# A change to a kernel

A Trainium2 kernel in raw Bass. Each change is traced through the code before it is run; then its result is given, and at the end why.

## The inputs

From the reference program:

~~~python
kernel_name = 'mk_seq_postln_d1_jaxref_r8_00c926'
~~~

The reference program's inputs, by name, type and shape:

~~~text
L0_attn_src: float32 [4, 1024, 128]
L0_attn_ln1_g: float32 [128]
L0_attn_ln1_b: float32 [128]
L0_attn_ln2_g: float32 [128]
L0_attn_ln2_b: float32 [128]
L0_attn_W1: float32 [128, 512]
L0_attn_b1: float32 [512]
L0_attn_W2: float32 [512, 128]
L0_attn_b2: float32 [128]
L0_ffn_w_q: float32 [128, 2048]
L0_ffn_bn_gamma: float32 [2048]
L0_ffn_bn_beta: float32 [2048]
L0_ffn_keys: float32 [8, 32, 2, 128]
L0_ffn_down_embed: float32 [1024, 128]
L0_ffn_up_embed: float32 [1024, 128]
~~~

## The kernel

This version passes the check below. Parts that the changes do not touch are left out, as marked.

~~~python
from contextlib import ExitStack
import concourse.bass as bass
from concourse import mybir
ALU = mybir.AluOpType
ACT = mybir.ActivationFunctionType
AX_X = mybir.AxisListType.X
F32 = mybir.dt.float32
BF16 = mybir.dt.bfloat16
F16 = mybir.dt.float16
P = 128
HEADS = 16
DH = 8
W = 32
WIN = 3 * W
GROUPS = 4
BLOCKS = P // W
VW = DH + 1
FF = 512
FC = FF // P
PK_HEADS = 8
KEYS = 32
TOPK = 8
EXPERTS = KEYS * KEYS
EC = EXPERTS // P
PH = 2 * PK_HEADS
EPS = 1e-5
TERMS = 4
CANDS = 28
GROUP = KEYS // 4
QB = 3
Q_SPLIT = (slice(0, 3 * QB), slice(3 * QB, PH))
MASKED = -1e30
SLACK = 2.0 ** -21
TABLES = "natural_log_exp_and_others"
def attention_and_product_keys(nc, x, x_wrapped, xT_wrapped, ln1_g, ln1_b, ln2_g, ln2_b, w1, b1, w2, b2, w_q, w_qT,
                               gamma, beta, keysT, downT, up, out):
    tokens = x.shape[0]
    NT = tokens // P
    NQ = NT // 4
    PAIRS = NT // 2
    T = xT_wrapped.shape[1]
    ROWS = 9 * DH
    KEY_COLS = 2 * P + 2 * W
    PART = HEADS * KEY_COLS
    CHUNKS = ((0, 1), (1, 4), (4, 8), (8, 12), (12, 16))
    COLS = [slice(2 * P * lo, 2 * P * (hi - 1) + KEY_COLS) for lo, hi in CHUNKS]
    WIDTH = [cols.stop - cols.start for cols in COLS]
    with ExitStack() as ctx:
        def sb(name, shape, dt=F32):
            return ctx.enter_context(nc.sbuf_tensor(name, shape, dt))
        def sem(name):
            return ctx.enter_context(nc.semaphore(name))
        def two(name, shape, dt=F32):
            return [sb(f"{name}{p}", shape, dt) for p in range(2)]
        def two_sems(name):
            return [sem(f"{name}{p}") for p in range(2)]
        ps = ctx.enter_context(nc.psum_tensor("ps", [P, 8, 512], F32))
        terms = nc.dram_tensor("terms", (PAIRS, 5 * DH, PART), BF16, kind="Internal").ap()
        ident = sb("ident", [P, P])
        ident_bf = sb("ident_bf", [P, P], BF16)
        ones = sb("ones", [P, P])
        zeros = sb("zeros", [P, P + 1], BF16)
        minus_half = sb("minus_half", [P, 16])
        fold4 = sb("fold4", [P, W])
        spread4 = sb("spread4", [W, P])
        band = sb("band", [W, WIN])
        mask = sb("mask", [P, 3 * BLOCKS * WIN], BF16)
        ln1_g_all = sb("ln1_g_all", [P, P])
        ln1_b_all = sb("ln1_b_all", [P, P])
# ... lines 70 to 74 left out
        w2_sb = sb("w2_sb", [P, FC, P])
        wq_sb = sb("wq_sb", [P, PH * P])
        wqT_sb = sb("wqT_sb", [P, PH, P])
        keysT_sb = sb("keysT_sb", [P, PH, KEYS])
# ... lines 79 to 81 left out
        up_sb = sb("up_sb", [P, EC, P])
        xT = sb("xT", [P, W + tokens + W])
        kept = sb("kept", [P, tokens])
        early = sb("early", [P, 4 * EXPERTS])
        prod_flat = sb("prod", [P, PART // 2])
        hid_flat = sb("hid", [P, PART // 2])
        q_flat, k_flat = ([flat[:, 0:PART // 2].bitcast(BF16)[0:ROWS] for flat in flats]
                          for flats in ((early, hid_flat), (xT, prod_flat)))
        q_rows, k_rows = ([flat.rearrange("p (h t) -> p h t", h=HEADS) for flat in flats] for flats in (q_flat, k_flat))
        v_raw = two("v_raw", [WIN, BLOCKS, P])
        v_ones = two("v_ones", [WIN, BLOCKS, HEADS, VW])
        x_tile = two("x_tile", [P, P])
        row_max = two("row_max", [P, GROUPS * BLOCKS])
        SCORES = GROUPS * BLOCKS * WIN
        arena = sb("arena", [P, 4 * SCORES + GROUPS * BLOCKS * P])
        shifted, probs = ([arena[:, (2 * a + p) * SCORES:(2 * a + p + 1) * SCORES].rearrange("p (k c) -> p k c", c=WIN)
                           for p in range(2)] for a in range(2))
        probsT = [arena[0:WIN, 4 * SCORES + g * BLOCKS * P:4 * SCORES + (g + 1) * BLOCKS * P].rearrange(
            "p (b i) -> p b i", b=BLOCKS) for g in range(GROUPS)]
        rdenom = two("rdenom", [P, 8])
        heads_out = two("heads_out", [P, GROUPS, BLOCKS, DH])
        x4 = two("x4", [P, 4, P])
        r1_x1 = sb("r1_x1", [P, 4, 4, P])
        r1 = [r1_x1[:, q] for q in range(2)]
        x1 = [r1_x1[:, 2 + q] for q in range(2)]
        x1_b2 = two("x1_b2", [P, 4, P])
        x_lnb = two("x_lnb", [P, 4, P])
        hidT = hid_flat[:, 0:2048].rearrange("p (c i) -> p c i", c=FC)
        x1T = hid_flat[:, 2048:2560]
        r2 = sb("r2", [P, 4, P])
        y2 = sb("y2", [P, 4, P])
        x3 = two("x3", [P, 4, P + 1])
        last_terms = sb("last_terms", [P, 3 * WIDTH[4] // 2])
        x_f32 = [hid_flat[:, 0:WIDTH[0]]] + [kept[:, sum(WIDTH[1:c]):sum(WIDTH[1:c + 1])] for c in range(1, 5)]
        x_terms = [flat.bitcast(BF16)[:, 0:3 * n].rearrange("p (a t) -> p a t", a=3) for flat, n in zip(
            (hid_flat[:, 512:1024], r1_x1[:].rearrange("p a b c -> p (a b c)"), wq_sb[:],
             wqT_sb[:].rearrange("p a d -> p (a d)"), last_terms[:]), WIDTH)]
        stats = sb("stats", [P, 12, 6])
        moments = sb("moments", [P, 12, 2])
        var_eps = sb("var_eps", [P, 12])
        rstd = sb("rstd", [P, 12])
        second_moment = sb("second_moment", [P, P + 1])
        prod = prod_flat[:, 0:PH * P].rearrange("p (a d) -> p a d", a=PH)
        q_mean = sb("q_mean", [P, PH])
        q_mean2 = sb("q_mean2", [P, PH])
        q_var = sb("q_var", [P, PH])
        q_rstd = sb("q_rstd", [P, PH])
        q_scale = sb("q_scale", [P, PH])
        q_shift = sb("q_shift", [P, PH])
        keys_scaled = sb("keys_scaled", [P, PH, KEYS])
        keys_shifted = sb("keys_shifted", [P, PH, KEYS])
        w_sim = sb("w_sim", [P, PH * KEYS])
        c_rows = sb("c_rows", [P, PH * KEYS], BF16)
        row_heads = sb("row_heads", [P, P], BF16)
        xT_tile = two("xT_tile", [P, P])
        top = two("top", [P, PH, TOPK])
        top_rel = sb("top_rel", [P, PH, TOPK])
        r3 = prod[:, 0:4, :]
        cand = sb("cand", [P, PK_HEADS, CANDS])
        best = two("best", [P, PK_HEADS, TOPK])
# ... lines 142 to 145 left out
        rel_exp = two("rel_exp", [P, PH, KEYS])
        def halves(flat):
            return [flat[:, p * EXPERTS:(p + 1) * EXPERTS] for p in range(2)]
        left = [v.rearrange("p (i h l) -> p i h l", i=KEYS, h=PK_HEADS) for v in halves(wqT_sb[:].rearrange("p a d -> p (a d)"))]
        right = [v.rearrange("p (j h l) -> p j h l", j=KEYS, h=PK_HEADS) for v in halves(wq_sb[:])]
        leftT = [v.rearrange("p (r i s) -> p r s i", i=KEYS, s=2) for v in halves(hidT[:].rearrange("p c i -> p (c i)"))]
        rightT_flat = halves(r1_x1[:].rearrange("p a b c -> p (a b c)"))
        rightT = [v.rearrange("p (r j s) -> p r s j", j=KEYS, s=2) for v in rightT_flat]
        blocks_of = [arena[:, p * 4 * EXPERTS:(p + 1) * 4 * EXPERTS].rearrange("p (q r j s) -> p q r s j", q=4, j=KEYS, s=2)
                     for p in range(2)]
        blocks_flat = [arena[:, p * 4 * EXPERTS:(p + 1) * 4 * EXPERTS].rearrange("p (q x) -> p q x", q=4) for p in range(2)]
        act = [early[:, p * EXPERTS:(p + 1) * EXPERTS] for p in range(2)]
        gated = halves(prod_flat[:])
        out_tile = two("out_tile", [P, P])
        stats4 = sb("stats4", [P, 6])
        mom4 = sb("mom4", [P, 2])
        var4 = sb("var4", [P, 1])
        rstd4 = sb("rstd4", [P, 1])
        shift4 = sb("shift4", [P, 1])
        weights_in = sem("weights_in")
        ident_ready = sem("ident_ready")
        consts_ready = sem("consts_ready")
        band_ready = sem("band_ready")
        band_spread = sem("band_spread")
        mask_ready = sem("mask_ready")
        x4_in = two_sems("x4_in")
        x_f32_in = [sem(f"x_f32_in{c}") for c in range(5)]
        x_high = sem("x_high")
        x_rest = sem("x_rest")
        x_mid = sem("x_mid")
        x_split = sem("x_split")
        terms_out = [sem(f"terms_out{c}") for c in range(5)]
        first_rows_in = two_sems("first_rows_in")
        rows_in = two_sems("rows_in")
        v_in = two_sems("v_in")
        x_in = two_sems("x_in")
        v_ready = sem("v_ready")
        scores_done = sem("scores_done")
        max_done = sem("max_done")
        shift_done = sem("shift_done")
        exp_done = sem("exp_done")
        pt_done = sem("pt_done")
        pt_copied = sem("pt_copied")
        pv_done = sem("pv_done")
        norm_step = sem("norm_step")
        norm_done = sem("norm_done")
        attn_done = sem("attn_done")
        r1_done = sem("r1_done")
        seq = sem("seq")
        r1_staged = sem("r1_staged")
        xlnb_ready = sem("xlnb_ready")
        stat_step = sem("stat_step")
        var_done = sem("var_done")
        rstd_done = sem("rstd_done")
        ln_step = sem("ln_step")
        x1_done = sem("x1_done")
        x1b2_done = sem("x1b2_done")
# ... lines 203 to 227 left out
        blocks_zeroed = sem("blocks_zeroed")
        xT_in = two_sems("xT_in")
        down_done = sem("down_done")
        gelu_done = sem("gelu_done")
# ... lines 232 to 250 left out
        leftT_done = sem("leftT_done")
        blocks_in = two_sems("blocks_in")
        outer_done = sem("outer_done")
        gated_done = sem("gated_done")
# ... lines 255 to 259 left out
        out_ready = sem("out_ready")
        stored = two_sems("stored")
        N_WEIGHTS = 15
        block = ctx.enter_context(nc.Block())
        def need(eng, s, n):
            if not isinstance(n, int) or n > 0:
                eng.wait_ge(s, n)
        def hold(eng):
            eng.sem_inc(seq, 1)
        def over_pairs(eng, n, body):
            body(0, True, False)
            with eng.Fori(1, n - 1) as i:
                body(i, False, False)
            body(n - 1, False, True)
        def bcast(ap, dim, n):
            wide = ap.unsqueeze(dim)
            return wide.broadcast_to([n if d == dim else size for d, size in enumerate(wide.shape)])
        def stretch(ap, n):
            return ap.broadcast_to(list(ap.shape[:-1]) + [n])
        def have(t):
            return not isinstance(t, int) or 0 <= t < NT
        def over_tiles(eng, body):
            for i in (-1, 0, 1):
                body(i)
            with eng.Fori(2, PAIRS - 2) as i:
                body(i)
            for i in (PAIRS - 2, PAIRS - 1, PAIRS):
                body(i)
        def tok(t, n=P):
            return bass.ds(t * P, n)
        @block.sync
        def _(sp):
            for c in range(5):
                sp.dma_start(x_f32[c], xT_wrapped[:, COLS[c]]).then_inc(x_f32_in[c], 16)
            def load_weights():
                row = lambda v: v.rearrange("(a d) -> a d", a=1).broadcast_to([P, P])
                for dst, src in (
                    (ln1_g_all[:], row(ln1_g)), (ln1_b_all[:], row(ln1_b)), (ln2_g_all[:], row(ln2_g)),
                    (ln2_b_all[:], row(ln2_b)), (b2_all[:], row(b2)),
                    (b1_col[:], b1), (w1_sb[:], w1), (w2_sb[:], w2.rearrange("(c p) d -> p c d", p=P)),
                    (wq_sb[:], w_q), (wqT_sb[:], w_qT), (keysT_sb[:], keysT), (gamma_sb[:], gamma), (beta_sb[:], beta),
                    (downT_sb[:], downT), (up_sb[:], up),
                ):
                    sp.dma_start(dst, src).then_inc(weights_in, 16)
            def keep_terms(c):
                sp.wait_ge(x_split, c + 1)
                for i in range(*CHUNKS[c]):
                    src = x_terms[c][:, :, 2 * P * (i - CHUNKS[c][0]):2 * P * (i - CHUNKS[c][0]) + KEY_COLS]
                    for at, n in ((0, 3), (3, 2)):
                        dst = terms[i, DH * at:DH * (at + n)].rearrange("(a c) (h t) -> (c h) a t", a=n, t=KEY_COLS)
                        sp.dma_start(dst, src[:, 0:n]).then_inc(terms_out[c], 16)
            def rows(i, u, landed, heads=slice(0, HEADS)):
                part = slice(heads.start * KEY_COLS, heads.stop * KEY_COLS)
                at = terms[bass.ds(i, 1), 0:1, part]
                for dst, step in ((q_flat[u], 0), (k_flat[u], DH * PART)):
                    sp.dma_start(dst[:, part], bass.AP(at.tensor, at.offset, [[PART, 3 * DH], [step, 3],
                                                                              [1, part.stop - part.start]])
                                 ).then_inc(landed, 16)
            def v_load(t, p):
                need(sp, v_ready, t - 1)
                at = x_wrapped[bass.ds(t * P, WIN), :]
                sp.dma_start(v_raw[p][:], bass.AP(at.tensor, at.offset, [[P, WIN], [W * P, BLOCKS], [1, P]])
                             ).then_inc(v_in[p], 16)
            def x_load(t, p):
                need(sp, r1_done, t - 1)
                sp.dma_start(x_tile[p][:], x[tok(t), :]).then_inc(x_in[p], 16)
            def b1_loads(j, first, last):
                if first:
                    for p in range(2):
                        v_load(p, p)
                        x_load(p, p)
                    keep_terms(0)
                    sp.wait_ge(terms_out[0], 32)
                    for half in range(2):
                        rows(0, 0, first_rows_in[half], slice(8 * half, 8 * half + 8))
                    keep_terms(1)
                    sp.wait_ge(terms_out[1], 96)
                    rows(1, 1, rows_in[1])
                    for p in range(2):
                        v_load(2 + p, p)
                    for c in range(2, 5):
                        keep_terms(c)
                    for c in range(2, 5):
                        sp.wait_ge(terms_out[c], 128)
                    load_weights()
                    for p in range(2):
                        x_load(2 + p, p)
                    return
                for u in range(2):
                    i = 2 * j + u
                    sp.wait_ge(scores_done, 2 * GROUPS * (i - 1))
                    rows(i, u, rows_in[u])
                    for p in range(2):
                        v_load(2 * i + p, p)
                        x_load(2 * i + p, p)
            over_pairs(sp, NQ, b1_loads)
            def b2_loads(i, first, last):
                for q in range(2):
                    n = 2 * i + q
                    need(sp, xlnb_ready, n - 1)
                    sp.dma_start(x4[q][:], x[bass.ds(n * 512, 512), :].rearrange("(a p) d -> p a d", p=P)
                                 ).then_inc(x4_in[q], 16)
            over_pairs(sp, NQ // 2, b2_loads)
            sp.wait_ge(x3T_copied, NQ)
            sp.wait_ge(blocks_zeroed, NQ)
            def x_columns(t, p):
                need(sp, sim_done, t - 1)
                hold(sp)
                sp.dma_start(xT_tile[p][:], xT[:, tok(t)]).then_inc(xT_in[p], 16)
            def fill_blocks(t, p):
                sp.wait_ge(rightT_done, t + 1)
                hold(sp)
                need(sp, outer_done, 2 * (t - 1))
                hold(sp)
                for q in range(4):
                    rows = slice(32 * q, 32 * q + 32)
                    sp.dma_start(blocks_flat[p][rows, q], rightT_flat[p][rows]).then_inc(blocks_in[p], 16)
            def store(t, p):
                sp.wait_ge(out_ready, t + 1)
                hold(sp)
                sp.dma_start(out[tok(t), :], out_tile[p][:]).then_inc(stored[p], 16)
            x_columns(0, 0)
            def d_dma(i):
                for p in range(2):
                    t, o = 2 * i + p, 1 - p
                    if have(t + 3):
                        x_columns(t + 3, o)
                    if have(t - 3):
                        store(t - 3, o)
                    if have(t):
                        fill_blocks(t, p)
            over_tiles(sp, d_dma)
            store(NT - 1, 1)
            for p in range(2):
                sp.wait_ge(stored[p], 16 * PAIRS)
        @block.gpsimd
        def _(pool):
            nc.gpsimd.memset(minus_half[:], -0.5)
            nc.gpsimd.memset(ones[:], 1.0)
            nc.gpsimd.memset(zeros[:], 0.0)
            for q in range(2):
                nc.gpsimd.memset(v_ones[q][:], 1.0)
                nc.gpsimd.memset(x3[q][:], 1.0)
                nc.gpsimd.memset(limits[q][:], 0.0)
            nc.gpsimd.memset(band[:], 0.0)
            nc.gpsimd.memset(ident[:], 0.0).then_inc(ident_ready, 1)
            pool.wait_ge(ident_ready, 1)
            nc.gpsimd.affine_select(out=ident[:], in_=ident[:], compare_op=ALU.not_equal, fill=1.0, base=0,
                                    pattern=[[-1, P]], channel_multiplier=1).then_inc(ident_ready, 1)
            nc.gpsimd.affine_select(out=band[:], in_=band[:], compare_op=ALU.is_ge, fill=MASKED, base=0,
                                    pattern=[[1, WIN]], channel_multiplier=-1).then_inc(band_ready, 1)
            pool.wait_ge(band_ready, 1)
            nc.gpsimd.affine_select(out=band[:], in_=band[:], compare_op=ALU.is_ge, fill=MASKED, base=2 * W,
                                    pattern=[[-1, WIN]], channel_multiplier=1).then_inc(band_ready, 1)
            def b1_operands(i, first, last):
                for p in range(2):
                    t = 2 * i + p
                    pool.wait_ge(v_in[p], 16 * (i + 1))
                    need(pool, pv_done, GROUPS * (t - 1))
                    hold(pool)
                    nc.gpsimd.tensor_copy(v_ones[p][:, :, :, 0:DH].rearrange("p b h d -> p (b h) d"),
                                          v_raw[p][:].rearrange("p b (h d) -> p (b h) d", d=DH)).then_inc(v_ready, 1)
            over_pairs(pool, PAIRS, b1_operands)
            pool.wait_ge(weights_in, 16 * N_WEIGHTS)
            def rsqrt(k, lo, hi):
                pool.wait_ge(var_done, k + 1)
                hold(pool)
                nc.gpsimd.tensor_tensor(rstd[:, 4 * lo:4 * hi], var_eps[:, 4 * lo:4 * hi], minus_half[:, 4 * lo:4 * hi],
                                        ALU.pow).then_inc(rstd_done, 1)
            def x_and_bias(n, i, q):
                pool.wait_ge(x4_in[q], 16 * (i + 1))
                need(pool, r3_done, n - 1)
                hold(pool)
                nc.gpsimd.tensor_tensor(x_lnb[q][:], x4[q][:], bcast(ln2_b_all[:], 1, 4), ALU.add
                                        ).then_inc(xlnb_ready, 1)
            def x1_and_bias(n, q):
                pool.wait_ge(x1_done, n + 1)
                need(pool, r2_done, n - 1)
                hold(pool)
                nc.gpsimd.tensor_tensor(x1_b2[q][:], x1[q], bcast(b2_all[:], 1, 4), ALU.add
                                        ).then_inc(x1b2_done, 1)
            rsqrt(0, 1, 3)
            x_and_bias(0, 0, 0)
            x1_and_bias(0, 0)
            pool.wait_ge(pv_done, GROUPS * NT)
            def b2_pool(i, first, last):
                for q in range(2):
                    n = 2 * i + q
                    rsqrt(2 * n + 1, 2 if last else 1, 2 if first and q == 0 else 3)
                    rsqrt(2 * n + 2, 0, 1)
                    if not (last and q == 1):
                        x1_and_bias(n + 1, 1 - q)
                        x_and_bias(n + 1, i + q, 1 - q)
                    nc.gpsimd.tensor_copy(arena[:, bass.ds(n * EXPERTS, EXPERTS)].rearrange("p (a d) -> p a d", d=P),
                                          bcast(zeros[:, 0:P], 1, EC)).then_inc(blocks_zeroed, 1)
            over_pairs(pool, NQ // 2, b2_pool)
            rsqrt(2 * NQ + 1, 2, 3)
            for part, ks in enumerate(Q_SPLIT):
                pool.wait_ge(q_var_done, part + 1)
# ... lines 459 to 498 left out
            def classes(t, p):
                pool.wait_ge(masked, 2 * t + 2)
                hold(pool)
                nc.gpsimd.tensor_tensor(left[p][:, :, :, 0:TERMS - 1], left[p][:, :, :, 0:TERMS - 1],
                                        left[p][:, :, :, 1:TERMS], ALU.subtract).then_inc(classes_done, 1)
            def scale_left(t, p):
                pool.wait_ge(classes_done, t + 1)
                hold(pool)
                ex = rel_exp[p][:, 0:PK_HEADS, :].rearrange("p h i -> p i h")
                nc.gpsimd.tensor_tensor(left[p][:, :, :, 0:TERMS - 1], left[p][:, :, :, 0:TERMS - 1],
                                        bcast(ex, 3, TERMS - 1), ALU.mult).then_inc(left_ready, 1)
            def last_scale(t):
                pool.wait_ge(d_var, t + 1)
                hold(pool)
                nc.gpsimd.tensor_tensor(rstd4[:], var4[:], minus_half[:, 0:1], ALU.pow).then_inc(rstd_step, 1)
                pool.wait_ge(rstd_step, t + 1)
                hold(pool)
                nc.gpsimd.tensor_scalar(shift4[:], mom4[:, 0:1], rstd4[:], -1.0, ALU.mult, ALU.mult).then_inc(d_rstd, 1)
# ... lines 517 to 520 left out
                        scale_right(t, p)
                    if have(t + 1):
                        tops(t + 1, o)
                    if have(t):
                        classes(t, p)
                    if have(t + 1):
                        thresholds(t + 1, o)
                    if have(t):
                        scale_left(t, p)
                    if have(t - 2):
                        last_scale(t - 2)
            over_tiles(pool, d_pool)
        @block.tensor
        def _(pe):
            pe.wait_ge(ident_ready, 2)
            pe.wait_ge(consts_ready, 3)
            pe.wait_ge(band_ready, 2)
            nc.tensor.matmul(ps[:, 2, 0:WIN], spread4[:], band[:], start=True, stop=True).then_inc(band_spread, 1)
            pe.wait_ge(mask_ready, 3)
            def scores(t, j, k, half):
                groups = (2 * half, 2 * half + 1)
                p, u = k % 2, k // 2
                kind = j % 2 if k == 0 else 1 + j % 2 if k == 3 else 1
                mask_at = bass.ds(kind * (BLOCKS * WIN), BLOCKS * WIN)
                if isinstance(t, int) and t == 0:
                    pe.wait_ge(first_rows_in[half], 32)
                elif half == 0:
                    need(pe, rows_in[u], 32 * (j + u))
                need(pe, shift_done, 2 * (t - 1) + half + 1)
                for b in range(BLOCKS):
                    for g in groups:
                        for h in range(4):
                            mm = nc.tensor.matmul(ps[32 * h:32 * h + 32, g, b * WIN:(b + 1) * WIN],
                                                  q_rows[u][:, 4 * g + h, p * P + (b + 1) * W:p * P + (b + 2) * W],
                                                  k_rows[u][:, 4 * g + h, p * P + b * W:p * P + b * W + WIN],
                                                  start=b == 0, stop=False,
                                                  skip_group_check=True)
                def edges_of(columns):
                    return columns.rearrange("p (b s c) -> p b s c", s=3, c=W)[:, :, 0:3:2]
                for g in groups:
                    nc.tensor.matmul(edges_of(ps[:, g, 0:BLOCKS * WIN]), ident_bf[:], edges_of(mask[:, mask_at]),
                                     start=False, stop=True, skip_group_check=True).then_inc(scores_done, 1)
            def probs_transpose(t, p, half):
                pe.wait_ge(exp_done, 2 * t + half + 1)
                if half == 0:
                    need(pe, r1_done, t - 1)
                for g in (2 * half, 2 * half + 1):
                    need(pe, pt_copied, GROUPS * t + g - 1)
                    for b in range(BLOCKS):
                        mm = nc.tensor.transpose(ps[0:WIN, 4 + g % 2, b * P:(b + 1) * P],
                                                 probs[p][:, g * BLOCKS + b, :], ident[:])
                    mm.then_inc(pt_done, 1)
            def values(t, p, half):
# ... lines 574 to 576 left out
                for g in (2 * half, 2 * half + 1):
                    pe.wait_ge(pt_copied, GROUPS * t + g + 1)
                    for b in range(BLOCKS):
                        k = (g % 2) * BLOCKS + b
                        for h in range(4):
                            mm = nc.tensor.matmul(ps[32 * h:32 * h + 32, 6 + half, k * VW:(k + 1) * VW],
                                                  probsT[g][:, b, 32 * h:32 * h + 32], v_ones[p][:, b, 4 * g + h, :],
                                                  start=True, stop=True)
                    mm.then_inc(pv_done, 1)
            def attn_out(t, p, copied):
                pe.wait_ge(norm_done, 2 * t + 2)
                pe.wait_ge(pt_copied, copied)
                for h in range(4):
                    for b in range(BLOCKS):
                        place = ps[32 * b:32 * b + 32, 4, 0:P].rearrange("p (g h d) -> p h g d", g=GROUPS, h=4)
                        mm = nc.tensor.matmul(place[:, h], ident[:, 32 * h:32 * h + 32], heads_out[p][:, :, b, :],
                                              start=True, stop=True)
                mm.then_inc(attn_done, 1)
            def b1_pe(j, first, last):
                for k in range(4):
                    t, p = 4 * j + k, k % 2
                    following = (t + 1, j + k // 3, (k + 1) % 4)
                    more = not (last and k == 3)
                    if more:
                        scores(*following, 0)
# ... lines 602 to 605 left out
                    values(t, p, 0)
                    if not (first and k == 0):
                        attn_out(t - 1, 1 - p, GROUPS * t + 3)
                    values(t, p, 1)
            for half in range(2):
                scores(0, 0, 0, half)
            over_pairs(pe, NQ, b1_pe)
            def feed_forward(n, q):
                pe.wait_ge(x1_done, n + 1)
                need(pe, x1T_copied, n)
                for a in range(4):
                    mm = nc.tensor.transpose(ps[:, 0, a * P:(a + 1) * P], x1[q][:, a, :], ident[:])
                mm.then_inc(x1T_done, 1)
                pe.wait_ge(x1T_copied, n + 1)
                for c in range(FC):
                    need(pe, relu_done, FC * n + c - 1)
                    nc.tensor.matmul(ps[:, 1 + c % 2, :], w1_sb[:, c * P:(c + 1) * P], x1T[:], start=True, stop=True
                                     ).then_inc(ff1_done, 1)
                pe.wait_ge(relu_done, FC * (n + 1))
                need(pe, r2_done, n)
                for a in range(4):
                    for c in range(FC):
                        mm = nc.tensor.matmul(ps[:, 3, a * P:(a + 1) * P], hidT[:, c, a * P:(a + 1) * P],
                                              w2_sb[:, c, :], start=(c == 0), stop=(c == FC - 1))
                mm.then_inc(ff2_done, 1)
            pe.wait_ge(weights_in, 16 * N_WEIGHTS)
            pe.wait_ge(shift_done, 2 * NT)
            feed_forward(0, 0)
            attn_out(NT - 1, 1, GROUPS * NT)
            pe.wait_ge(r1_done, NT)
            nc.tensor.matmul(ps[:, 5, 0:P + 1], ident_bf[:], zeros[:], start=True, stop=False,
                             skip_group_check=True)
            def result_products(n, q):
                pe.wait_ge(x3_done, n + 1)
                need(pe, x3T_copied, n)
                for a in range(4):
                    mm = nc.tensor.transpose(ps[:, 4, a * P:(a + 1) * P], x3[q][:, a, 0:P], ident[:])
                mm.then_inc(x3T_done, 1)
                for a in range(4):
                    mm = nc.tensor.matmul(ps[:, 5, 0:P + 1], x3[q][:, a, 0:P], x3[q][:, a, :], start=False, stop=True,
                                          skip_group_check=True)
                mm.then_inc(gram_done, 1)
            def b2_pe(i, first, last):
                for q in range(2):
                    if not (last and q == 1):
                        feed_forward(2 * i + q + 1, 1 - q)
                    if not (first and q == 0):
                        result_products(2 * i + q - 1, 1 - q)
            over_pairs(pe, NQ // 2, b2_pe)
            result_products(NQ - 1, 1)
            pe.wait_ge(moment_ready, 1)
            for k in range(PH):
                if k == 4 * QB:
                    pe.wait_ge(x3T_copied, NQ)
                mm = nc.tensor.matmul(ps[:, k // QB, (k % QB) * (P + 1):(k % QB + 1) * (P + 1)],
                                      wq_sb[:, k * P:(k + 1) * P], second_moment[:], start=True, stop=True)
                if k % QB == QB - 1 or k == PH - 1:
                    mm.then_inc(z_banks, 1)
            for part, ks in enumerate(Q_SPLIT):
                pe.wait_ge(keys_ready, part + 1)
                nc.tensor.matmul(ps[:, 7 * part, ks.start * KEYS:ks.stop * KEYS], ones[:],
                                 keys_shifted[:, ks].rearrange("p a k -> p (a k)"), start=True, stop=True
                                 ).then_inc(c_row_done, 1)
                for k in range(ks.start, ks.stop):
                    for g in range(4):
                        mm = nc.tensor.matmul(ps[32 * g:32 * g + 32, 6, k * KEYS:(k + 1) * KEYS],
                                              wqT_sb[:, k, 32 * g:32 * g + 32], keys_scaled[:, k, :],
                                              start=True, stop=True)
# ... lines 674 to 676 left out
            def similarities(t, p, i):
                pe.wait_ge(xT_in[p], 16 * (i + 1))
                need(pe, masked, 2 * (t - 1))
                nc.tensor.matmul(ps[:, p, :], xT_tile[p][:], w_sim[:], start=True, stop=False, skip_group_check=True)
                nc.tensor.matmul(ps[:, p, :], row_heads[:], c_rows[:], start=False, stop=True, skip_group_check=True
                                 ).then_inc(sim_done, 1)
# ... lines 683 to 696 left out
            def down(t):
                for half in range(2):
                    need(pe, gelu_done, 2 * (t - 1) + half + 1)
                    for c in range(4 * half, 4 * half + 4):
                        mm = nc.tensor.matmul(ps[:, 4 + half, (c % 4) * P:(c % 4 + 1) * P],
                                              downT_sb[:, c * P:(c + 1) * P],
                                              xT[:, tok(t)].rearrange("p (q r k) -> p r q k", q=4, k=4),
                                              start=True, stop=True)
                    mm.then_inc(down_done, 1)
            def up_projection(t, p):
                need(pe, out_ready, t - 1)
                nc.tensor.matmul(ps[:, 6 + p, 0:P], ident[:], kept[:, tok(t)], start=True, stop=False)
                pe.wait_ge(gated_done, 2 * t + 2)
                pairs = gated[p].rearrange("p (c k z) -> p c z k", c=EC // 2, z=2)
                for c in range(EC):
                    mm = nc.tensor.matmul(ps[:, 6 + p, 0:P], pairs[:, c // 2, c % 2], up_sb[:, c, :], start=False,
                                          stop=(c == EC - 1))
                mm.then_inc(up_done, 1)
# ... lines 715 to 727 left out
        def _(a):
            def copy(out_ap, in_ap):
                return nc.scalar.activation(out_ap, in_ap, ACT.Copy)
            for c in range(5):
                a.wait_ge(x_f32_in[c], 16)
                copy(x_terms[c][:, 0], x_f32[c]).then_inc(x_high, 1)
                a.wait_ge(x_rest, c + 1)
                copy(x_terms[c][:, 1], x_f32[c]).then_inc(x_mid, 1)
            def exps(t, p):
                for half in range(2):
                    a.wait_ge(shift_done, 2 * t + half + 1)
                    need(a, pt_done, GROUPS * (t - 2) + 2 * half + 2)
                    s = slice(8 * half, 8 * half + 8)
                    nc.scalar.activation(probs[p][:, s, :], shifted[p][:, s, :], ACT.Exp).then_inc(exp_done, 1)
            def probs_copy(t):
                for g in range(GROUPS):
                    a.wait_ge(pt_done, GROUPS * t + g + 1)
                    need(a, pv_done, GROUPS * (t - 1) + g + 1)
                    copy(probsT[g][:].rearrange("p b i -> p (b i)"), ps[0:WIN, 4 + g % 2, :]).then_inc(pt_copied, 1)
            def stage(n, q):
                a.wait_ge(r1_done, 4 * n + 4)
                need(a, x1_done, n - 1)
                copy(r1[q].rearrange("p a d -> p (a d)"), kept[:, bass.ds(n * 512, 512)]).then_inc(r1_staged, 1)
            exps(0, 0)
            def b1_act(i, first, last):
                if last:
                    stage(0, 0)
                    stage(1, 1)
                for p in range(2):
                    probs_copy(2 * i + p)
                    if not (last and p == 1):
                        exps(2 * i + p + 1, 1 - p)
            over_pairs(a, PAIRS, b1_act)
            a.wait_ge(weights_in, 16 * N_WEIGHTS)
            def hidden(n):
                a.wait_ge(x1T_done, n + 1)
                need(a, ff1_done, FC * n)
                copy(x1T[:], ps[:, 0, :]).then_inc(x1T_copied, 1)
                need(a, ff2_done, n)
                for c in range(FC):
                    a.wait_ge(ff1_done, FC * n + c + 1)
                    nc.scalar.activation(hidT[:, c, :], ps[:, 1 + c % 2, :], ACT.Relu, bias=b1_col[:, c:c + 1]
                                         ).then_inc(relu_done, 1)
# ... lines 771 to 779 left out
            hidden(0)
            def b2_act(i, first, last):
                for q in range(2):
                    n = 2 * i + q
# ... lines 784 to 791 left out
            def gelus(t, p):
                need(a, gated_done, 2 * (t - 1))
                for half in range(2):
                    a.wait_ge(down_done, 2 * t + half + 1)
                    nc.scalar.activation(
                        act[p][:, half * 512:(half + 1) * 512].rearrange("p (j k s) -> p j s k", j=2, s=2),
                        ps[:, 4 + half, :].rearrange("p (j s k) -> p j s k", j=2, s=2), ACT.Gelu_apprx_tanh
                    ).then_inc(gelu_done, 1)
            def best_exps(t, p):
                a.wait_ge(best_done, t + 1)
                nc.scalar.activation(best_exp[p][:], best[p][:], ACT.Exp).then_inc(bestexp_done, 1)
            def rel_exps(t, p):
                a.wait_ge(rel_done, t + 1)
                need(a, left_ready, t - 1)
                nc.scalar.activation(rel_exp[p][:].rearrange("p a k -> p (a k)"), ps[:, p, :], ACT.Exp
                                     ).then_inc(relexp_done, 1)
            def last_norm(t, p, i):
                a.wait_ge(d_rstd, t + 1)
                need(a, stored[p], 16 * i)
                nc.scalar.activation(out_tile[p][:], ps[:, 6 + p, 0:P], ACT.Identity, bias=shift4[:], scale=rstd4[:]
                                     ).then_inc(out_ready, 1)
# ... lines 813 to 828 left out
        def _(v):
            V = nc.vector
# ... lines 831 to 837 left out
            def split_x(c):
                v.wait_ge(x_high, c + 1)
                V.tensor_tensor(x_f32[c], x_f32[c], x_terms[c][:, 0], ALU.subtract).then_inc(x_rest, 1)
                v.wait_ge(x_mid, c + 1)
                V.tensor_tensor(x_terms[c][:, 2], x_f32[c], x_terms[c][:, 1], ALU.subtract).then_inc(x_split, 1)
            split_x(0)
            v.wait_ge(band_spread, 1)
# ... lines 845 to 849 left out
            def shift(t, p, half):
                at = 8 * half
                sc = ps[:, 2 * half:2 * half + 2, 0:BLOCKS * WIN].rearrange("p a (b c) -> p a b c", c=WIN)
                mx = row_max[p][:, at:at + 8]
                v.wait_ge(scores_done, GROUPS * t + 2 * half + 2)
                V.tensor_reduce(mx.rearrange("p (a b) -> p a b", a=2), sc, AX_X, ALU.max).then_inc(max_done, 1)
                v.wait_ge(max_done, 2 * t + half + 1)
# ... lines 857 to 860 left out
            def normalise(t, p, half):
                pv = ps[:, 6 + half, 0:8 * VW].rearrange("p (k c) -> p k c", c=VW)
                n = 2 * t + half
                v.wait_ge(pv_done, GROUPS * t + 2 * half + 2)
                V.reciprocal(rdenom[half][:], pv[:, :, DH]).then_inc(norm_step, 1)
                v.wait_ge(norm_step, n + 1)
                if half == 0:
                    need(v, attn_done, t - 1)
                V.tensor_tensor(heads_out[p][:, 2 * half:2 * half + 2].rearrange("p g b d -> p (g b) d"), pv[:, :, 0:DH],
                                bcast(rdenom[half][:], 2, DH), ALU.mult).then_inc(norm_done, 1)
            def residual(t, i, p):
                v.wait_ge(attn_done, t + 1)
                v.wait_ge(x_in[p], 16 * (i + 1))
                V.tensor_tensor(kept[:, tok(t)], ps[:, 4, 0:P], x_tile[p][:], ALU.add).then_inc(r1_done, 1)
            for c in range(1, 5):
                split_x(c)
            shift(0, 0, 0)
            shift(0, 0, 1)
            def ln_stats(norm, src):
                for a in range(4):
                    last = V.bn_stats(stats[:, 4 * norm + a, :], src[:, a, :])
                return last
            def ln_moments(k, lo, hi):
# ... lines 884 to 889 left out
                V.tensor_scalar(var_eps[:, 4 * lo:4 * hi], moments[:, 4 * lo:4 * hi, 1], EPS, None, ALU.add
                                ).then_inc(var_done, 1)
            def ln_apply(norm, src, dst, done):
                for a in range(4):
                    j = 4 * norm + a
                    last = V.tensor_scalar(dst[:, a, :], src[:, a, :], moments[:, j, 0:1], rstd[:, j:j + 1],
                                           ALU.subtract, ALU.mult)
                last.then_inc(done, 1)
            def ln1_stats(n, q, place=1):
                v.wait_ge(r1_staged, n + 1)
                return ln_stats(place, r1[q])
            def ln1_apply(n, q, place=1):
                ln_apply(place, r1[q], y2, ln_step)
                v.wait_ge(ln_step, 2 * n + 1)
                V.tensor_tensor(y2[:], y2[:], bcast(ln1_g_all[:], 1, 4), ALU.mult).then_inc(ln_step, 1)
                v.wait_ge(ln_step, 2 * n + 2)
                need(v, x1b2_done, n - 1)
                need(v, x1T_done, n - 1)
                V.tensor_tensor(x1[q], y2[:], bcast(ln1_b_all[:], 1, 4), ALU.add).then_inc(x1_done, 1)
            def ln2_stats(n, q):
                v.wait_ge(ff2_done, n + 1)
                v.wait_ge(x1b2_done, n + 1)
                V.tensor_tensor(r2[:], ps[:, 3, :].rearrange("p (a d) -> p a d", a=4), x1_b2[q][:], ALU.add
                                ).then_inc(r2_done, 1)
                v.wait_ge(r2_done, n + 1)
                return ln_stats(0, r2)
            def ln2_apply(n, q):
                ln_apply(0, r2, r2, r2_normed)
                v.wait_ge(r2_normed, n + 1)
                V.tensor_tensor(r2[:], r2[:], bcast(ln2_g_all[:], 1, 4), ALU.mult).then_inc(r2_scaled, 1)
                v.wait_ge(r2_scaled, n + 1)
                v.wait_ge(xlnb_ready, n + 1)
                V.tensor_tensor(r3, r2[:], x_lnb[q][:], ALU.add).then_inc(r3_done, 1)
            def ln3_stats(n):
                v.wait_ge(r3_done, n + 1)
                return ln_stats(2, r3)
            def ln3_apply(n, q):
                need(v, gram_done, n - 1)
                need(v, x3_kept, n - 1)
                ln_apply(2, r3, x3[q][:, :, 0:P], x3_done)
            def b1_dve(i, first, last):
                if last:
                    v.wait_ge(weights_in, 16 * N_WEIGHTS)
                    ln1_stats(0, 0)
                    ln1_stats(1, 1, 2).then_inc(stat_step, 1)
# ... lines 935 to 949 left out
            ln1_apply(1, 1, 2)
            def b2_dve(i, first, last):
                for q in range(2):
                    n = 2 * i + q
# ... lines 954 to 956 left out
                    if not last:
                        step = ln1_stats(n + 2, q)
                    step.then_inc(stat_step, 1)
                    ln_moments(2 * n + 1, 2 if last else 1, 3 if with_ln3 else 2)
                    ln2_stats(n, q).then_inc(stat_step, 1)
# ... lines 962 to 969 left out
            over_pairs(v, NQ // 2, b2_dve)
            ln3_stats(NQ - 1).then_inc(stat_step, 1)
            ln_moments(2 * NQ + 1, 2, 3)
            v.wait_ge(rstd_done, 2 * NQ + 2)
            ln3_apply(NQ - 1, 1)
            v.wait_ge(gram_done, NQ)
            V.tensor_scalar(second_moment[:], ps[:, 5, 0:P + 1], 1.0 / tokens, None, ALU.mult).then_inc(moment_ready, 1)
            def q_moments(b):
                n = min(QB, PH - QB * b)
                v.wait_ge(z_banks, b + 1)
                z3 = ps[:, b, 0:n * (P + 1)].rearrange("p (k c) -> p k c", c=P + 1)
                V.tensor_copy(q_mean[:, QB * b:QB * b + n], z3[:, :, P])
                V.tensor_tensor(prod[:, QB * b:QB * b + n, :], z3[:, :, 0:P], wqT_sb[:, QB * b:QB * b + n, :], ALU.mult
                                ).then_inc(prod_done, 1)
            def q_sums(b):
                n = min(QB, PH - QB * b)
                v.wait_ge(prod_done, b + 1)
                return V.tensor_reduce(q_var[:, QB * b:QB * b + n], prod[:, QB * b:QB * b + n, :], AX_X, ALU.add)
            def q_variance(part):
                ks = Q_SPLIT[part]
                V.tensor_tensor(q_mean2[:, ks], q_mean[:, ks], q_mean[:, ks], ALU.mult).then_inc(q_step, 1)
                v.wait_ge(q_step, 3 * part + 2)
                V.tensor_tensor(q_var[:, ks], q_var[:, ks], q_mean2[:, ks], ALU.subtract).then_inc(q_step, 1)
                v.wait_ge(q_step, 3 * part + 3)
                V.tensor_scalar(q_var[:, ks], q_var[:, ks], 0.0, EPS, ALU.max, ALU.add).then_inc(q_var_done, 1)
# ... lines 995 to 1043 left out
            def top_pairs(t, p):
                v.wait_ge(cand_ready, t + 1)
                hold(v)
                for h in range(PK_HEADS):
                    last = V.max(best[p][:, h, :], cand[:, h, :])
                last.then_inc(best_done, 1)
            def edges(t, p):
                v.wait_ge(limits_done, t + 1)
                V.tensor_reduce(limits[p][:, :, 0:2], limits[p][:, :, 6:10].rearrange("p h (a e) -> p h a e", e=2), AX_X,
                                ALU.min).then_inc(edges_done, 1)
            def normaliser(t, p):
                v.wait_ge(bestexp_done, t + 1)
                V.tensor_reduce(z[:], best_exp[p][:], AX_X, ALU.add).then_inc(z_done, 1)
                v.wait_ge(z_done, t + 1)
                need(v, scaled, t - 1)
                V.reciprocal(rz[p][:], z[:]).then_inc(rz_done, 1)
            def masks(t, p):
                sims = ps[:, p, :].rearrange("p (a h k) -> p a k h", a=2, h=PK_HEADS)
                v.wait_ge(relexp_done, t + 1)
                V.tensor_tensor(right[p], bcast(sims[:, 1], 3, TERMS), bcast(limits[p][:, :, 3:7], 1, KEYS), ALU.is_ge
                                ).then_inc(masked, 1)
                v.wait_ge(edges_done, t + 1)
                V.tensor_tensor(left[p], bcast(sims[:, 0], 3, TERMS), bcast(limits[p][:, :, 0:4], 1, KEYS), ALU.is_ge
                                ).then_inc(masked, 1)
            def turn_right(t, p, i):
                v.wait_ge(right_ready, t + 1)
                need(v, blocks_in[p], 64 * i)
                V.transpose(rightT[p].rearrange("p r s j -> p j r s"), right[p].rearrange("p j h l -> p j (h l)")
                            ).then_inc(rightT_done, 1)
            def turn_left(t, p):
                v.wait_ge(left_ready, t + 1)
                need(v, outer_done, 2 * (t - 1))
                V.transpose(leftT[p].rearrange("p r s i -> p i r s"), left[p].rearrange("p i h l -> p i (h l)")
                            ).then_inc(leftT_done, 1)
            def gate(t, p):
                v.wait_ge(gelu_done, 2 * t + 2)
                need(v, up_done, t - 1)
                out4, act4 = (b.rearrange("p (j a x) -> p j a x", j=EC // 2, a=2) for b in (gated[p], act[p]))
                for half in range(2):
                    v.wait_ge(outer_done, 2 * t + half + 1)
                    V.tensor_tensor(out4[:, :, half], ps[:, 2 + half, :].rearrange("p (j x) -> p j x", j=EC // 2),
                                    act4[:, :, half], ALU.mult).then_inc(gated_done, 1)
            def last_moments(t, p):
# ... lines 1087 to 1093 left out
                V.tensor_scalar(var4[:], mom4[:, 1:2], EPS, None, ALU.add).then_inc(d_var, 1)
            v.wait_ge(x3_kept, NQ)
            def d_dve(i):
                for p in range(2):
# ... lines 1098 to 1115 left out
_OUT = ((4, 1024, 128), "float32")
def kernel(**inputs):
# ... lines 1118 to 1138 left out
    args = [nc.dram_tensor(k, v.shape, mybir.dt.from_np(v.dtype), kind="ExternalInput").ap() for k, v in arrays.items()]
    out = nc.dram_tensor("out", (4096, 128), F32, kind="ExternalOutput").ap()
# ... lines 1141 to 1144 left out
~~~

## The check

Each version is built for the chip and then run in the instruction-level simulator with its race detector on. The run must end, and the outputs must be finite and agree with the reference within bounds. A version can fail by a data race, a semaphore race, a deadlock, NaN or inf, wrong values, a read of memory that it has not written, or a refusal by the build. The simulator fills memory that was never written with NaN and refuses most reads of bytes that still belong to an earlier tile.

## Change 1, to the kernel above

~~~diff
--- before.py
+++ after.py
@@ -1,3 +1,4 @@
+import itertools
 from contextlib import ExitStack
 import concourse.bass as bass
 from concourse import mybir
@@ -39,10 +40,11 @@
     NQ = NT // 4
     PAIRS = NT // 2
     T = xT_wrapped.shape[1]
-    ROWS = 9 * DH
+    ROWS = 100
+    PLACES = ((0, 0), (64, 12))
     KEY_COLS = 2 * P + 2 * W
     PART = HEADS * KEY_COLS
-    CHUNKS = ((0, 1), (1, 4), (4, 8), (8, 12), (12, 16))
+    CHUNKS = ((0, 2), (2, 4), (4, 8), (8, 12), (12, 16))
     COLS = [slice(2 * P * lo, 2 * P * (hi - 1) + KEY_COLS) for lo, hi in CHUNKS]
     WIDTH = [cols.stop - cols.start for cols in COLS]
     with ExitStack() as ctx:
@@ -112,9 +114,9 @@
         y2 = sb("y2", [P, 4, P])
         x3 = two("x3", [P, 4, P + 1])
         last_terms = sb("last_terms", [P, 3 * WIDTH[4] // 2])
-        x_f32 = [hid_flat[:, 0:WIDTH[0]]] + [kept[:, sum(WIDTH[1:c]):sum(WIDTH[1:c + 1])] for c in range(1, 5)]
+        x_f32 = [arena[:, 0:WIDTH[0]]] + [kept[:, sum(WIDTH[1:c]):sum(WIDTH[1:c + 1])] for c in range(1, 5)]
         x_terms = [flat.bitcast(BF16)[:, 0:3 * n].rearrange("p (a t) -> p a t", a=3) for flat, n in zip(
-            (hid_flat[:, 512:1024], r1_x1[:].rearrange("p a b c -> p (a b c)"), wq_sb[:],
+            (arena[:, 1024:2048], r1_x1[:].rearrange("p a b c -> p (a b c)"), wq_sb[:],
              wqT_sb[:].rearrange("p a d -> p (a d)"), last_terms[:]), WIDTH)]
         stats = sb("stats", [P, 12, 6])
         moments = sb("moments", [P, 12, 2])
@@ -175,7 +177,7 @@
         x_mid = sem("x_mid")
         x_split = sem("x_split")
         terms_out = [sem(f"terms_out{c}") for c in range(5)]
-        first_rows_in = two_sems("first_rows_in")
+        rows_cleared = sem("rows_cleared")
         rows_in = two_sems("rows_in")
         v_in = two_sems("v_in")
         x_in = two_sems("x_in")
@@ -293,14 +295,13 @@
                 sp.dma_start(x_f32[c], xT_wrapped[:, COLS[c]]).then_inc(x_f32_in[c], 16)
             def load_weights():
                 row = lambda v: v.rearrange("(a d) -> a d", a=1).broadcast_to([P, P])
-                for dst, src in (
+                return iter((
                     (ln1_g_all[:], row(ln1_g)), (ln1_b_all[:], row(ln1_b)), (ln2_g_all[:], row(ln2_g)),
                     (ln2_b_all[:], row(ln2_b)), (b2_all[:], row(b2)),
                     (b1_col[:], b1), (w1_sb[:], w1), (w2_sb[:], w2.rearrange("(c p) d -> p c d", p=P)),
                     (wq_sb[:], w_q), (wqT_sb[:], w_qT), (keysT_sb[:], keysT), (gamma_sb[:], gamma), (beta_sb[:], beta),
                     (downT_sb[:], downT), (up_sb[:], up),
-                ):
-                    sp.dma_start(dst, src).then_inc(weights_in, 16)
+                ))
             def keep_terms(c):
                 sp.wait_ge(x_split, c + 1)
                 for i in range(*CHUNKS[c]):
@@ -308,13 +309,14 @@
                     for at, n in ((0, 3), (3, 2)):
                         dst = terms[i, DH * at:DH * (at + n)].rearrange("(a c) (h t) -> (c h) a t", a=n, t=KEY_COLS)
                         sp.dma_start(dst, src[:, 0:n]).then_inc(terms_out[c], 16)
-            def rows(i, u, landed, heads=slice(0, HEADS)):
-                part = slice(heads.start * KEY_COLS, heads.stop * KEY_COLS)
-                at = terms[bass.ds(i, 1), 0:1, part]
-                for dst, step in ((q_flat[u], 0), (k_flat[u], DH * PART)):
-                    sp.dma_start(dst[:, part], bass.AP(at.tensor, at.offset, [[PART, 3 * DH], [step, 3],
-                                                                              [1, part.stop - part.start]])
-                                 ).then_inc(landed, 16)
+            def rows(i):
+                u = i % 2
+                for flat, step in ((q_flat[u], 0), (k_flat[u], DH)):
+                    for place, first in PLACES:
+                        at = terms[i, first:first + 1]
+                        sp.dma_start(flat[place:place + 36], bass.AP(at.tensor, at.offset, [[PART, 12], [step * PART, 3],
+                                                                                            [1, PART]])
+                                     ).then_inc(rows_in[u], 16)
             def v_load(t, p):
                 need(sp, v_ready, t - 1)
                 at = x_wrapped[bass.ds(t * P, WIN), :]
@@ -323,36 +325,33 @@
             def x_load(t, p):
                 need(sp, r1_done, t - 1)
                 sp.dma_start(x_tile[p][:], x[tok(t), :]).then_inc(x_in[p], 16)
-            def b1_loads(j, first, last):
-                if first:
+            weights = load_weights()
+            for i in range(PAIRS):
+                if i == 0:
                     for p in range(2):
                         v_load(p, p)
                         x_load(p, p)
                     keep_terms(0)
-                    sp.wait_ge(terms_out[0], 32)
-                    for half in range(2):
-                        rows(0, 0, first_rows_in[half], slice(8 * half, 8 * half + 8))
+                    sp.wait_ge(rows_cleared, 4)
+                    sp.wait_ge(terms_out[0], 64)
+                    rows(0)
+                    rows(1)
                     keep_terms(1)
-                    sp.wait_ge(terms_out[1], 96)
-                    rows(1, 1, rows_in[1])
-                    for p in range(2):
-                        v_load(2 + p, p)
-                    for c in range(2, 5):
-                        keep_terms(c)
-                    for c in range(2, 5):
-                        sp.wait_ge(terms_out[c], 128)
-                    load_weights()
-                    for p in range(2):
-                        x_load(2 + p, p)
-                    return
-                for u in range(2):
-                    i = 2 * j + u
-                    sp.wait_ge(scores_done, 2 * GROUPS * (i - 1))
-                    rows(i, u, rows_in[u])
-                    for p in range(2):
-                        v_load(2 * i + p, p)
-                        x_load(2 * i + p, p)
-            over_pairs(sp, NQ, b1_loads)
+                    continue
+                if i in (1, 3, 4):
+                    keep_terms(2 + i // 2)
+                for c in range(1, 5):
+                    if i + 1 == CHUNKS[c][0]:
+                        sp.wait_ge(terms_out[c], 32 * (CHUNKS[c][1] - CHUNKS[c][0]))
+                if i + 1 < PAIRS:
+                    sp.wait_ge(scores_done, 2 * GROUPS * i)
+                    rows(i + 1)
+                for p in range(2):
+                    v_load(2 * i + p, p)
+                    x_load(2 * i + p, p)
+                if i >= 5:
+                    for dst, src in itertools.islice(weights, 2):
+                        sp.dma_start(dst, src).then_inc(weights_in, 16)
             def b2_loads(i, first, last):
                 for q in range(2):
                     n = 2 * i + q
@@ -411,6 +410,9 @@
             pool.wait_ge(band_ready, 1)
             nc.gpsimd.affine_select(out=band[:], in_=band[:], compare_op=ALU.is_ge, fill=MASKED, base=2 * W,
                                     pattern=[[-1, WIN]], channel_multiplier=1).then_inc(band_ready, 1)
+            for flat in (early, xT, hid_flat, prod_flat):
+                nc.gpsimd.memset(flat[W:2 * W, 0:PART // 2], 0.0).then_inc(rows_cleared, 1)
+            pool.wait_ge(rows_cleared, 4)
             def b1_operands(i, first, last):
                 for p in range(2):
                     t = 2 * i + p
@@ -542,10 +544,8 @@
                 p, u = k % 2, k // 2
                 kind = j % 2 if k == 0 else 1 + j % 2 if k == 3 else 1
                 mask_at = bass.ds(kind * (BLOCKS * WIN), BLOCKS * WIN)
-                if isinstance(t, int) and t == 0:
-                    pe.wait_ge(first_rows_in[half], 32)
-                elif half == 0:
-                    need(pe, rows_in[u], 32 * (j + u))
+                if half == 0:
+                    pe.wait_ge(rows_in[u], 64 * (j + 1))
                 need(pe, shift_done, 2 * (t - 1) + half + 1)
                 for b in range(BLOCKS):
                     for g in groups:
~~~

### Trace

1. Hunks, in order.
- Adds `import itertools`.
- `ROWS` goes from 72 to 100, `PLACES = ((0, 0), (64, 12))` is new, and `CHUNKS` now opens with (0, 2), (2, 4).
- `x_f32[0]` and `x_terms[0]` move from `hid_flat` to `arena[:, 0:576]` and `arena[:, 1024:2048]`.
- Semaphores: `first_rows_in` goes, `rows_cleared` comes.
- `load_weights` returns an iterator.
- `rows(i)` issues four DMAs, all on `rows_in[u]`.
- The sync loop is unrolled over 16 pairs, with rows prefetched one pair ahead and weights two per trip from i = 5.
- Pool zeroes partitions 32 to 63 of `early`, `xT`, `hid_flat`, `prod_flat`.
- `scores` waits `64 * (j + 1)` when `half == 0`.

2. Sizes. NT = 32, NQ = 8, PAIRS = 16, KEY_COLS = 320, PART = 5120. WIDTH is 256 + 320 = 576 for chunks 0 and 1, and 768 + 320 = 1088 for the rest. The `kept` slices total 576 + 3·1088 = 3840, within 4096. `x_terms[0]` needs 1728 bf16 of the 2048 in its arena slice. `x_terms[2]` needs 3264 of the 4096 in `wq_sb`. No tile grows except through `last_terms`, whose WIDTH[4] is unchanged.

3. Do the four DMAs build the same nine products? `terms[i]` holds rows for terms 0,1,2,0,1, eight rows each. The removed code read q row r and k rows r + 8s for r in 0..23, s in 0..2. The new pattern `[[PART, 12], [step * PART, 3], [1, PART]]` starts at row 0 or 12, with step 0 for q and 8 for k. Partitions 0..35 carry r = 0..11 and 64..99 carry r = 12..23. The top k row is 12 + 11 + 16 = 39 of 40. Both sides name 36·5120 elements. The pairing is intact and in bounds, and the SBUF side steps partitions only in dim 0.

4. What do partitions 36..63 hold, since the matmul now contracts over 100? `nc.gpsimd.memset(flat[W:2 * W, 0:PART // 2], 0.0)` writes 2560 fp32 words, which is all 5120 bf16 columns, in each of the four buffers. q and k are zero there, so the products add 0. The operands still start at partition 0, and the outputs stay at partitions 32h. GpSimd writing SBUF is legal.

5. Is the memset ordered with the DMA that rewrites partitions 32..35, and with PE? Sync has `sp.wait_ge(rows_cleared, 4)` before `rows(0)` and `rows(1)`. Four memsets add one each, so 4 means all four are complete. PE reads only after `rows_in[u]` reaches 64 from DMAs issued behind that wait. The chain closes for both buffers.

6. Could the memset of `hid_flat` hit the input split? `x_f32[0]` and `x_terms[0]` no longer live there; of the other printed users of `hid_flat`, `hidT` and `x1T` are written in phase two. `rows(1)` may fill `hid_flat` at once because it stands behind `sp.wait_ge(terms_out[0], 64)` and `sp.wait_ge(rows_cleared, 4)`.

7. The arena alias. SCORES = 1536, so `shifted[0]` covers 0..1535 and `shifted[1]` starts at 1536; `x_f32[0]` and `x_terms[0]` lie under both. Can `shift(0, 0, 0)` overwrite terms still being stored? It waits on `scores_done`, which needs `rows_in[0]` at 64, which needs DMAs issued after `sp.wait_ge(terms_out[0], 64)`. Chunk 0 stores 2 pairs × 2 DMAs × 16 = 64, the full count. ACT's reads of `x_f32[0]` end before `x_mid`, which `split_x(0)` awaits. `shifted[1]` and the later `probs` come behind the same chain. This holds on every schedule. The body of `shift` is partly left out, but its scores wait is printed.

8. Row counts. Pair i = 2j + u is the (j+1)th on `rows_in[u]`, each adding 64, so the wait is `64 * (j + 1)`. First: t = 0, j = 0, 64. Middle: t = 8, j = 2, pair 4, the third on u = 0, 192. Last: t = 31, j = 7, pair 15, the eighth on u = 1, 512. Following scores pass `j + k // 3`, so k = 3 moves to j + 1 correctly. Half 1 follows half 0 on the in-order PE queue.

9. Could a later fill mix into an earlier count, or overwrite a live buffer? `rows(i + 1)` waits `scores_done >= 8 * i`. A tile adds 4 and a pair 8, so pair i − 1, the last user of that buffer, is finished. At i = 1 the value is 8 before `rows(2)`, at i = 14 it is 112 before `rows(15)`, and i = 15 issues none. A `rows_in` wait has therefore passed before the next increments of its semaphore are issued.

10. DRAM terms. Writes of pairs 2,3 come from `keep_terms(1)`; i = 1 waits `terms_out[1] >= 64` before `rows(2)`. `keep_terms(2)`, (3), (4) run at i = 1, 3, 4. The waits for 128 fall at i = 3, 7, 11, before `rows(4)`, `rows(8)`, `rows(12)`. Every wait takes its chunk's full total, which the Trainium skill's DMA page requires before data counts as landed.

11. Weights. Items 0,1 go at i = 5; `wq_sb` and `wqT_sb` are items 8 and 9, at i = 9. `wq_sb` held chunk 2 terms (awaited at i = 3) and `wqT_sb` chunk 3 terms (awaited at i = 7). The single fifteenth item goes at i = 12, making 240, as N_WEIGHTS demands. An exhausted iterator yields nothing afterwards.

12. Does delaying weights or fusing waits cause a cycle? The printed weight waits are at the last trip of `b1_dve` or after the first phase. Sync passes i = 12 once `r1_done` reaches 24, well before tile 28. In trip i, `x_load(2i + 1)` needs `r1_done >= 2i`, so attention output for tile 2i − 1, issued in PE step 2i. That step needs scores of tile 2i + 1 (`rows(i)`, issued a trip earlier) and v tile 2i, loaded just before. `v_load(2i + 1)` needs tile 2i − 1 copied, and its load was the trip before. `keep_terms` waits only on splits, which precede `shift` on DVE. No cycle appears; `b1_pe` and `b1_dve` are partly left out and are not guessed.

13. `r1_x1` held chunk 1 terms. Its first overwrite, `stage(0, 0)`, runs in ACT's last trip, long after i = 1 awaited `terms_out[1]`. The removed `first_rows_in` has no printed user left. `v_in` and `x_in` keep one 16 per tile, guarded by the same `need` lines.

14. Weighing: the riskiest new access is the arena overlay with `shifted`, closed by `sp.wait_ge(terms_out[0], 64)` ahead of `rows(0)`. Next comes the zero gap in partitions 36..63, closed by `sp.wait_ge(rows_cleared, 4)`. No fault follows from the printed lines, so the version is expected to pass, with some doubt left to the lines left out.

Verdict before the run: it passes the check (chance of passing: 87 in 100).

### Result

The version passed the check. It also gave the right result on a Trainium2 chip.

## Why change 1 passed

A near version failed with a data race:

~~~text
RaceCondition: Serialization hazard (Pool instruction with Q7 core 0 writing SBUF partitions 32-47 then Pool instruction with Q7 core 2 writing SBUF partitions 32-47): the earlier instruction is Pool instruction #23 and engine Pool is only synchronized with Pool instructions through #18 when the current instruction issues; two Q7 cores both reading, or both writing, the same 16 SBUF partitions at the same time can corrupt data and hang the Pool engine (seen on trn2 hardware). Make the Pool engine wait for the earlier instruction's completion before it issues the current one.
Earlier instruction:
[cut]
~~~

From that version to this one:

~~~diff
--- before.py
+++ after.py
@@ -413,4 +413,5 @@
             for flat in (early, xT, hid_flat, prod_flat):
                 nc.gpsimd.memset(flat[W:2 * W, 0:PART // 2], 0.0).then_inc(rows_cleared, 1)
+            pool.wait_ge(rows_cleared, 4)
             def b1_operands(i, first, last):
                 for p in range(2):
~~~

The fragile place is the Pool queue around the new clears. `nc.gpsimd.memset(flat[W:2 * W, 0:PART // 2], 0.0)` starts at partition 32, so Q7 core 0 writes partitions 32-47. The next compute instruction on that queue, the `tensor_copy` into `v_ones[p]`, starts at partition 0, so core 2 writes 32-47. The buffers differ, but the rule, stated by the message, concerns two cores on the same 16 partitions at once, not the same bytes. The skill's GPSIMD page adds that consecutive Pool instructions are no barrier between cores.

`pool.wait_ge(rows_cleared, 4)` on Pool closes it: four clears add one each, so 4 means all have completed. The copy's other waits do not help: for the first tiles `v_in` counts a DMA that sync issues before its own `sp.wait_ge(rows_cleared, 4)`, and the `pv_done` wait is absent. The near version lacks only this line, and its message names core 0 then core 2 writing 32-47. Instruction #23 is likely the last clear.

Before the clears, the full-height memsets and the `ident` select also start at 0. `pool.wait_ge(band_ready, 1)` follows them, and likely is what covers them ("through #18"). The last `band` select touches only partitions 0-31, and the four clears share one core map.

The rest holds by full-count waits, such as `sp.wait_ge(terms_out[0], 64)`.

The trace in hindsight. The pass was forecast with the decisive risk unexamined. No step weighs the clears against the `tensor_copy` behind them on Pool; step 1 omits the Pool wait, and step 5 treats only the sync engine's wait of the same count. Step 14's ranking of riskiest accesses therefore misses the place where the near version failed.

Step 7 is false in "`x_f32[0]` and `x_terms[0]` lie under both": `x_f32[0]` is columns 0..575, under `shifted[0]` (0..1535) only; `x_terms[0]` covers 1024..1887 and spans both. Its ordering argument still holds. The other counts recompute: 64, 192, 512 for `rows_in`, 8 and 112 for `scores_done`, 240 for the weights.

Steps 7 and 12 touch left-out lines of `shift`, `b1_pe` and `b1_dve`; the result settles that no deadlock arises there.

To carry over. When a change adds a GpSimd instruction whose operand starts at a partition other than 0, map its Q7 cores and those of its Pool neighbours to 16-partition groups, and look for a Pool wait on completion wherever different cores meet the same group, even in different buffers.
